# A change to a kernel

A Trainium2 kernel in raw Bass for eight cores. Each change is traced through the code before it is run; then its result is given, and at the end why.

## The inputs

The reference program's inputs, by name, type and shape, before any split over the cores:

~~~text
L0_attn_hidden_states: float32 [1, 1024, 256]
L0_attn_W_qkvz: float32 [256, 12288]
L0_attn_W_ba: float32 [256, 64]
L0_attn_conv_w: float32 [8192, 4]
L0_attn_dt_bias: float32 [32]
L0_attn_A_log: float32 [32]
L0_attn_norm_weight: float32 [128]
L0_attn_W_out: float32 [4096, 256]
L0_ffn_w_router: float32 [256, 16]
L0_ffn_we1: float32 [16, 256, 128]
L0_ffn_we3: float32 [16, 256, 128]
L0_ffn_we2: float32 [16, 128, 256]
L0_ffn_ws1: float32 [256, 512]
L0_ffn_ws3: float32 [256, 512]
L0_ffn_ws2: float32 [512, 256]
L0_c: float32 [1, 256]
L0_wmod: float32 [256, 1536]
~~~

## The kernel

This version passes the check below. Parts that the changes do not touch are left out, as marked.

~~~python
import numpy as np
import concourse.bass as bass
from concourse import mybir
from contextlib import ExitStack
F32 = mybir.dt.float32
F32R = mybir.dt.float32r
ALU = mybir.AluOpType
ACT = mybir.ActivationFunctionType
AX = mybir.AxisListType
CORES = 8
T, D = 1024, 256
C = 128
NC = T // C
OWN = NC - 1
KT = D // 128
NP = 16
NH = 2 * NP
PW = 768
QCOL, KCOL, VCOL, ZCOL = 0, 128, 256, 512
TAPS = 4
QT = C + TAPS - 1
NE, NS, TOPK = 16, 4, 4
NT = NE + NS
HB = 64
BB = 16
QB = 2 * BB
NB = C // BB
UG = 8
NU = 2 * NC
SLOTS = 100
PE_SLOTS = {
# ... lines 32 to 48 left out
ACT_SLOTS = {
# ... lines 50 to 65 left out
DVE_SLOTS = {
# ... lines 67 to 82 left out
POOL_SLOTS = {
# ... lines 84 to 87 left out
SP_SLOTS = {
# ... lines 89 to 94 left out
FIRST = ("gate_rows", "decays_turned", "products_turned", "exps", "decay", "gates", "residual_gates", "softplus", "beta",
         "products", "tables")
def order(slots):
    parts = [(n * SLOTS + at, n, i, name, j) for n in range(NP) for i, (name, ats) in enumerate(slots.items())
             if "@" not in name and (n == 0 or name not in FIRST)
             for j, at in enumerate(slots.get(f"{name}@{n}", ats))]
    return [(n, name, j) for _, n, _, name, j in sorted(parts)]
def history(j):
    return [u for u in range(4 * j, 4 * j + 4) if u % NC != OWN]
A_PARTS, I_PARTS = ("k", "v0", "nk", "kk", "v1", "qz", "kq", "vt"), ("y0", "kt", "u0", "y1", "u1", "z0", "zt", "t1", "g", "xo")
A_BANKS, I_BANKS = 2, 3
NORM = 54
C_ID = 0
C_MASK = C_ID + 4 * 128
C_ONE = C_MASK + QB
C_N = C_ONE + 1
class Count:
    def __init__(self, sem, per):
        self.sem, self.per, self.passed = sem, per, {}
    def need(self, eng, n, k):
        value = n * self.per + k
        if value > self.passed.get(eng, 0):
            eng.wait_ge(self.sem, value)
            self.passed[eng] = value
def adaln_block(nc, x, valid, w_qkvz, w_ba, conv_w, dt_bias, a_log, norm_w, w_out, w_router, we1, we3, we2,
                ws1, ws3, ws2, c_in, wmod, consts, d_alpha, d_last, d_blocks, d_inverses, out):
    ctx = ExitStack()
    with ctx:
        def sb(name, shape, dtype=F32):
            return ctx.enter_context(nc.sbuf_tensor(name, shape, dtype))
        def sem(name):
            return ctx.enter_context(nc.semaphore(name))
        def counted(name, per):
            return Count(sem(name), per)
        cst = sb("cst", [128, C_N])
        h_hi, h_lo = sb("h_hi", [128, KT, T], F32R), sb("h_lo", [128, KT, T], F32R)
        h_own = sb("h_own", [128, KT, QT])
        w_hi, w_lo = sb("w_hi", [128, KT, 3 * 128], F32R), sb("w_lo", [128, KT, 3 * 128], F32R)
# ... lines 133 to 144 left out
        sq_k = sb("sq_k", [128, NC, C])
        lt = sb("lt", [128, NU, C])
        am = [sb(f"am{i}", [128, NU, C]) for i in range(2)]
        amq = [sb(f"amq{i}", [128, 2, C]) for i in range(3)]
        km = sb("km", [128, NU, C])
        vp = [sb(f"vp{i}", [128, NC, 2, C]) for i in range(2)]
        nt = [sb(f"nt{i}", [128, BB, BB]) for i in range(2)]
        xg = [sb(f"xg{i}", [128, BB, BB]) for i in range(2)]
        pg = sb("pg", [128, BB, BB])
        xd = sb("xd", [128, NU, QB])
        xt = sb("xt", [128, NU, HB])
        xc = sb("xc", [128, NU, QB])
        yc = sb("yc", [128, NU, HB])
        xf = sb("xf", [128, NU, C])
        xo = sb("xo", [128, 2, C])
        gk = [sb(f"gk{i}", [128, NU, C]) for i in range(2)]
        st = sb("st", [128, 2, C])
        rr = sb("rr", [128, 2, C])
        uu = sb("uu", [128, 2, C])
        o1 = sb("o1", [128, 2, C])
        o2 = sb("o2", [128, 2, C])
        ogt = sb("ogt", [128, 2, C])
        tab = sb("tab", [128, NP, 3, 2, NC])
        nk = [sb(f"nk{i}", [128, 5, NC]) for i in range(3)]
        sj = sb("sj", [128, 2, NC])
        wl = [sb(f"wl{i}", [128, 2, NC]) for i in range(2)]
        half = sb("half", [128, 2, NC])
        ss = sb("ss", [128, 4, 2])
        nw = sb("nw", [128, 1])
        sm = sb("sm", [128, 128])
        modc = sb("modc", [128, 8])
        shift = sb("shift", [128, KT, NC])
        vld = sb("vld", [128, NC])
        gate = sb("gate", [128, 2, D])
        acc = sb("acc", [128, D])
        acc2 = kT[2][:, 0:2, :].rearrange("p a b -> p (a b)")
        x_own = kT[2][:, 2:4, :].rearrange("p a b -> p (a b)")
        bank = [ctx.enter_context(nc.psum_tensor(f"bank{i}", [128, 512], F32)) for i in range(8)]
        A_RING, I_RING, STEP, OB = bank[0:2], bank[2:5], bank[5:7], bank[7]
        ident = cst[:, C_ID:C_ID + 128]
        ones = cst[:, C_ONE:C_ONE + 1]
        def bc(ap, shape):
            return ap.broadcast_to(shape)
        flags = {}
        def flag(name):
            if name not in flags:
                flags[name] = sem(name)
            return flags[name]
        steps = {}
        def link(eng, name, ins):
            steps[name] = steps.get(name, 0) + 1
            ins.then_inc(flag(name), 1)
            eng.wait_ge(flag(name), steps[name])
        w_in = [counted(f"w_loaded{i}", 16) for i in range(2)]
        cw_in = [counted(f"taps_loaded{i}", 48) for i in range(2)]
        wo_in = [counted(f"wout_loaded{i}", 16) for i in range(3)]
        al_in = counted("decays_loaded", 16)
        split = counted("weights_split", 1)
        hi_ready = counted("weights_rounded", 1)
        full = {part: counted(f"{part}_filled", len(PE_SLOTS[part])) for part in A_PARTS + I_PARTS}
        k_copied, v0_copied, v1_copied = (counted(f"{w}_copied", 2) for w in ("keys", "first_values", "second_values"))
        qz_done = counted("query_and_gate_copied", 1)
        k_tap = counted("key_tap_added", 2)
        v_tap = [counted(f"value_tap_added{h}", 2) for h in range(2)]
        q_tap = counted("query_tap_added", 2)
        k_conv, q_conv, v_conv = (counted("key_conv", 1), counted("query_conv", 1),
                                  [counted(f"value_conv{h}", 1) for h in range(2)])
        k_silu, q_silu = counted("key_silu", 1), counted("query_silu", 1)
        v_silu = [counted(f"value_silu{h}", 1) for h in range(2)]
        sqk_ready, sqq_ready = counted("key_squares", 1), counted("query_squares", 1)
        nk_ready, nq_ready = counted("key_norms", 1), counted("query_norm", 1)
        inv_norm = counted("inverse_norms_ready", 1)
        sj_ready = counted("key_factors_ready", 1)
        wl_ready = counted("key_scales_ready", 1)
        rs_ready = counted("roots_ready", 2)
        lt_ready = counted("decay_products_ready", 4)
        kk_copied = counted("key_products_scaled", 4)
        am_ready = counted("triangles_ready", 2)
        amq_ready = counted("query_products_ready", 1)
        km_done = counted("keys_scaled", 4)
        vp_done = counted("values_scaled", 4)
        blocks_stored, blocks_in = counted("blocks_in_dram", 16 * NB), counted("blocks_loaded", 16)
        base = counted("substitution_steps", 2 * (BB - 1))
        inverses_stored, xd_in = counted("inverses_in_dram", 16), counted("inverses_placed", 16 * NB)
        turned = counted("blocks_turned", 2)
        yc_ready, xc_added, xt_turned, xf_copied = (counted(w, 2) for w in (
            "level0_product", "level0_added", "level0_turned", "level0_copied"))
        y1_done, p_done = counted("level1_product", 2), counted("level1_added", 2)
        z0_done, zt_done, t1_done = (counted(w, 1) for w in ("first_last_product", "both_last_products", "second_added"))
        g_done, xo_done = counted("g_copied", 4), counted("own_inverse_turned", 1)
        ks_full, r_ready = counted("key_state_full", 2 * OWN), counted("r_ready", 2 * OWN)
        gr_full, st_ready = counted("state_step_full", 2 * OWN), counted("state_ready", 2 * OWN)
        qs_full, pu_full, pu_copied = (counted(w, 1) for w in ("query_state_full", "query_u_full", "query_u_copied"))
        o1_ready, o2_ready, og_full, ogt_ready, wo_full, acc_done = (counted(w, 1) for w in (
            "o1_ready", "o2_ready", "o_turned", "o_turned_copied", "out_full", "out_added"))
        acc_half = counted("first_half_added", 1)
        ss_ready, f_step = counted("square_sums", 2), counted("scale_steps", 3)
        drained = {"k": k_copied, "v0": v0_copied, "nk": nk_ready, "kk": kk_copied, "v1": v1_copied, "qz": qz_done,
                   "kq": amq_ready, "vt": vp_done, "y0": yc_ready, "kt": km_done, "u0": xc_added, "y1": y1_done,
                   "u1": p_done, "z0": z0_done, "zt": zt_done, "t1": t1_done, "g": g_done, "xo": xo_done}
        banks, before = {}, {}
        for parts, ring in ((A_PARTS, A_RING), (I_PARTS, I_RING)):
            fills = [fill for fill in order(PE_SLOTS) if fill[1] in parts]
            for i, fill in enumerate(fills):
                banks[fill] = ring[i % len(ring)]
                before[fill] = fills[i - len(ring)] if i >= len(ring) else None
        def bank_of(n, part, j):
            return banks[n, part, j]
# ... lines 253 to 255 left out
        x_v = x.rearrange("(c p) d -> p c d", p=128)
        al_v = d_alpha.rearrange("(g h) c t -> g (h c) t", h=2)
        xs = vT[:, :, :].rearrange("p a (b d) -> p (a b) d", d=D)
        am_flat = [a[:, :, :].rearrange("p u c -> p (u c)") for a in am]
        wmod_sb = am_flat[0][:, 0:KT * 4 * D].rearrange("p (k m) -> p k m", k=KT)
        wgate_sb = am_flat[1][:, 0:KT * 2 * D].rearrange("p (k m) -> p k m", k=KT)
        pre = xt[:, :, :].rearrange("p a b -> p (a b)").rearrange("p (a b) -> p a b", b=128)
        hT = vp[1][:, :, :, :].rearrange("p c a b -> p (c a b)").rearrange("p (k t) -> p k t", k=KT)
        wba_sb = pre[:, 0, :].rearrange("p (k m) -> p k m", k=KT)
        dtb, alg = pre[:, 1, 0:NH], pre[:, 1, NH:2 * NH]
# ... lines 266 to 278 left out
        def flat(t):
            return t[:, :, :].rearrange("p a b -> p (a b)")
        BAB, MODB, GATEB = bank[4], bank[5], bank[6]
        e_w1 = [t.rearrange("p (e k h) -> p e k h", k=KT, h=128) for t in (
            xpad[0][:, 0:T], xpad[1][:, 0:T], flat(lt)[:, 0:T], flat(lt)[:, T:2 * T])]
        e_w3 = [t.rearrange("p (e k h) -> p e k h", k=KT, h=128) for t in (
            flat(km)[:, 0:T], flat(km)[:, T:2 * T], xpad[2][:, 0:T], cacc[1][:, 0:T])]
# ... lines 286 to 290 left out
        HE, QE = NE // 2, NE // 4
        def expert(t):
            if t < NE:
                return e_w1[t // QE][:, t % QE], e_w3[t // QE][:, t % QE], e_w2[t // HE][:, t % HE]
            return s_w1[:, t - NE], s_w3[:, t - NE], s_w2[:, t - NE]
        x2 = o1[:, :, :].rearrange("p a b -> p (a b)")
        h2 = rr
        gT = kT[0][:, 0:4, :]
        sg = kT[0][:, 4:8, :]
        lg = kT[1][:, 0, 0:NE]
        pv = kT[1][:, 1, 0:NE + TOPK]
        rep = kT[1][:, 2, 0:NE + TOPK]
        top = kT[1][:, 3, 0:8]
        cwt = kT[1][:, 4, 0:NT]
        row = kT[1][:, 5, 0:1]
        block = ctx.enter_context(nc.Block())
        @block.sync
        def _(sp):
            sp.dma_start(xs, x_v).then_inc(flag("x_loaded"), 16)
            sp.dma_start(cT, c_in.rearrange("a (k p) -> p (a k)", p=128), allow_slow_non_contiguous=True).then_inc(
                flag("c_loaded"), 16)
            wm_v = wmod.rearrange("(k p) (a m) -> p k a m", p=128, m=D)
            for i, slot in enumerate((0, 1, 3, 4)):
                sp.dma_start(wmod_sb[:, :, i * D:(i + 1) * D], wm_v[:, :, slot, :]).then_inc(flag("wmod_loaded"), 16)
            sp.dma_start(cst[:, :], consts).then_inc(flag("consts_loaded"), 16)
            sp.dma_start(vld[:, :], valid).then_inc(flag("valid_loaded"), 16)
            sp.dma_start(wba_sb, w_ba.rearrange("(k p) m -> p k m", p=128)).then_inc(flag("wba_loaded"), 16)
            sp.dma_start(dtb, bc(dt_bias.unsqueeze(0), [128, NH])).then_inc(flag("gates_loaded"), 16)
            sp.dma_start(alg, bc(a_log.unsqueeze(0), [128, NH])).then_inc(flag("gates_loaded"), 16)
            for i, slot in enumerate((2, 5)):
                sp.dma_start(wgate_sb[:, :, i * D:(i + 1) * D], wm_v[:, :, slot, :]).then_inc(flag("wgate_loaded"), 16)
            sp.dma_start(nw[:, :], norm_w.unsqueeze(1)).then_inc(flag("nw_loaded"), 16)
            def weights(n):
                par = n % 2
                split.need(sp, n - 2, 1)
                full["qz"].need(sp, n - 2, 1)
                sp.dma_start(wq[par][:, :, :], w_v[:, :, n * PW:(n + 1) * PW]).then_inc(w_in[par].sem, 16)
                k_conv.need(sp, n - 2, 1)
                q_conv.need(sp, n - 2, 1)
                v_conv[0].need(sp, n - 2, 1)
                v_conv[1].need(sp, n - 2, 1)
                sp.dma_start(cw[par][:, 0:1, :], cw_v[:, NP + n:NP + n + 1, :]).then_inc(cw_in[par].sem, 16)
                sp.dma_start(cw[par][:, 1:2, :], cw_v[:, n:n + 1, :]).then_inc(cw_in[par].sem, 16)
                sp.dma_start(cw[par][:, 2:4, :], cw_v[:, 2 * (NP + n):2 * (NP + n) + 2, :]).then_inc(cw_in[par].sem, 16)
            def decays(n):
                am_ready.need(sp, n - 1, 2)
                wl_ready.need(sp, n - 1, 1)
                amq_ready.need(sp, n - 1, 1)
                sp.dma_start(lt[:, :, :], bc(al_v[n:n + 1], [128, NU, C])).then_inc(al_in.sem, 16)
            def out_weights(n):
                wo_full.need(sp, n - 3, 1)
                sp.dma_start(wo[n % 3][:, :, :], wo_v[:, 2 * n:2 * n + 2, :]).then_inc(wo_in[n % 3].sem, 16)
            def gather(n):
                am_ready.need(sp, n, 2)
                blocks_in.need(sp, n - 2, 16)
                for b in range(NB):
                    sp.dma_start(d_blocks[n % 2, :, b].rearrange("u i t -> i u t"),
                                 am[n % 2][BB * b:BB * (b + 1), :, BB * b:BB * (b + 1)]).then_inc(blocks_stored.sem, 16)
            def load_blocks(n):
                blocks_stored.need(sp, n, blocks_stored.per)
                base.need(sp, n - 2, base.per)
                sp.dma_start(nt[n % 2][:, :, :].rearrange("p i t -> p (i t)"),
                             d_blocks[n % 2].rearrange("u b i t -> (u b) (i t)")).then_inc(blocks_in.sem, 16)
            def store_inverses(n):
                base.need(sp, n, base.per)
                xd_in.need(sp, n - 2, xd_in.per)
                sp.dma_start(d_inverses[n % 2].rearrange("u b i t -> (u b) (i t)"),
                             xg[n % 2][:, :, :].rearrange("p i t -> p (i t)")).then_inc(inverses_stored.sem, 16)
            def scatter(n):
                inverses_stored.need(sp, n, 16)
                full["u0"].need(sp, n - 1, 2)
                turned.need(sp, n - 1, 2)
                if n == 0:
                    sp.wait_ge(flag("pads_cleared"), 1)
                for b in range(NB):
                    at = BB * (b % 2)
                    sp.dma_start(xd[BB * b:BB * (b + 1), :, at:at + BB],
                                 d_inverses[n % 2, :, b].rearrange("u i t -> i u t")).then_inc(xd_in.sem, 16)
            weights(0)
            weights(1)
            sp.wait_ge(flag("last_ready"), 1)
            sp.dma_start(d_last, last32).then_inc(flag("last_in_dram"), 16)
            sp.wait_ge(flag("decays_ready"), 1)
            sp.dma_start(d_alpha.rearrange("h c t -> h (c t)"),
                         alT.rearrange("h c t -> h (c t)")).then_inc(flag("decays_in_dram"), 16)
            sp.wait_ge(flag("last_in_dram"), 16)
            sp.dma_start(lastb, bc(d_last.rearrange("h c -> (h c)").unsqueeze(0), [128, NH * NC])).then_inc(
                flag("last_spread"), 16)
            sp.wait_ge(flag("decays_in_dram"), 16)
            steps_of = {"weights": weights, "decays": decays, "gather": gather, "blocks_in": load_blocks,
                        "out_weights": out_weights, "blocks_out": store_inverses, "scatter": scatter}
# ... lines 382 to 419 left out
        PE = nc.tensor
        @block.tensor
        def _(pe):
# ... lines 423 to 441 left out
            for c in range(NC):
                for k in range(KT):
                    pe.wait_ge(flag(f"hT_ready{k}"), c + 1)
                for k in range(KT):
                    last = PE.matmul(BAB[:, 64 * c:64 * (c + 1)], hT[:, k, C * c:C * (c + 1)], wba_sb[:, k, :],
                                     start=(k == 0), stop=(k == KT - 1))
            last.then_inc(flag("gates_projected"), 1)
            def fill(n, part, j=0):
                held = before[n, part, j]
                if held is not None:
                    read = drained[held[1]]
                    read.need(pe, held[0], (held[2] + 1) * read.per // full[held[1]].per)
                return bank_of(n, part, j)
            def project(b, col, q):
                parts = [(w, h, k) for w, h in ((w_hi, h_hi), (w_hi, h_lo), (w_lo, h_hi)) for k in range(KT)]
                for i, (w, h, k) in enumerate(parts):
                    last = PE.matmul(b[:, :], w[:, k, col - KCOL:col - KCOL + 128], h[:, k, 512 * q:512 * (q + 1)],
                                     start=(i == 0), stop=(i == len(parts) - 1))
                return last
            def blocks(b, at, g, lhs, rhs, rows=(0, QB, HB, HB + QB), shift=0):
                for i in range(UG):
                    u = UG * g + i
                    for p in rows:
                        last = PE.matmul(b[p + shift:p + shift + QB, at + QB * i:at + QB * (i + 1)], lhs(u, p), rhs(u, p),
                                         start=True, stop=True)
                return last
            def block(t):
                return lambda u, p: t[p:p + QB, u, 0:QB]
            def turned_block(u, p):
                at = QB if p == HB + QB else 0
                return xt[p:p + QB, u, at:at + QB]
            def part(n, name, j):
                keys, a = kT[n % 3], am[n % 2]
                if name == "gate_rows":
                    pe.wait_ge(flag("silu_c_spread"), 1)
                    pe.wait_ge(flag("wgate_loaded"), 32)
                    for j in range(2):
                        for k in range(KT):
                            last = PE.matmul(GATEB[:, D * j:D * (j + 1)], scb[:, k, :],
                                             wgate_sb[:, k, j * D:(j + 1) * D], start=(k == 0), stop=(k == KT - 1))
                    last.then_inc(flag("gate_rows"), 1)
                elif name == "decays_turned":
                    pe.wait_ge(flag("alpha_ready"), 1)
                    pe.wait_ge(flag("b_copied"), 1)
                    pe.wait_ge(flag("mods_stored"), 1)
                    for c in range(NC):
                        last = PE.transpose(bank[4 + c // 4][0:NH, 128 * (c % 4):128 * (c % 4 + 1)],
                                            tmp[3][:, NH * c:NH * (c + 1)], ident)
                    last.then_inc(flag("alpha_turned"), 1)
                elif name == "products_turned":
                    pe.wait_ge(flag("products_ready"), 1)
                    pe.wait_ge(flag("gates_stored"), 1)
                    for c in range(NC):
                        last = PE.transpose(bank[6][:, NH * c:NH * (c + 1)], eT[:, c, :], ident[0:NH, 0:NH])
                    last.then_inc(flag("products_turned"), 1)
                elif name in ("k", "v0", "v1"):
                    b = fill(n, name, j)
                    split.need(pe, n, 1)
                    if n == 0:
                        pe.wait_ge(flag("h_split"), 2)
                    project(b, {"k": KCOL, "v0": VCOL, "v1": VCOL + 128}[name], j).then_inc(full[name].sem, 1)
                elif name == "nk":
                    b = fill(n, name)
                    sqk_ready.need(pe, n, 1)
                    for c in range(NC):
                        last = PE.matmul(b[:, NORM * c:NORM * c + C], sq_k[:, c, :], bc(ones, [128, C]), start=True, stop=True)
                    last.then_inc(full["nk"].sem, 1)
                elif name == "kk":
                    b = fill(n, name, j)
                    k_silu.need(pe, n, 1)
                    for i in range(4):
                        c = 4 * j + i
                        last = PE.matmul(b[:, C * i:C * (i + 1)], keys[:, c, :], keys[:, c, :], start=True, stop=True)
                    last.then_inc(full["kk"].sem, 1)
                elif name == "qz":
                    b = fill(n, name)
                    w_in[n % 2].need(pe, n // 2, 16)
                    for k in range(KT):
                        PE.matmul(b[:, 0:QT], wq[n % 2][:, k, QCOL:QCOL + 128], h_own[:, k, :],
                                  start=(k == 0), stop=(k == KT - 1))
                    for k in range(KT):
                        last = PE.matmul(b[:, 256:512], h_own[:, k, TAPS - 1:QT], wq[n % 2][:, k, ZCOL:ZCOL + D],
                                         start=(k == 0), stop=(k == KT - 1))
                    last.then_inc(full["qz"].sem, 1)
                elif name == "kq":
                    b = fill(n, name)
                    q_silu.need(pe, n, 1)
                    PE.matmul(b[:, 0:C], keys[:, OWN, :], qT[n % 3][:, :], start=True, stop=True)
                    sqq_ready.need(pe, n, 1)
                    PE.matmul(b[:, C:C + 1], sq_q[:, :], ones, start=True, stop=True).then_inc(full["kq"].sem, 1)
                elif name == "vt":
                    b = fill(n, name, j)
                    for h in range(2):
                        v_silu[h].need(pe, n, 1)
                    for i in range(4):
                        c, h = 2 * j + i // 2, i % 2
                        last = PE.transpose(b[:, C * i:C * (i + 1)], vT[:, h, C * c:C * (c + 1)], ident)
                    last.then_inc(full["vt"].sem, 1)
                elif name == "y0":
                    if n == 0:
                        pe.wait_ge(flag("tables_ready"), 1)
                    b = fill(n, name, j)
# ... lines 544 to 547 left out
                elif name == "kt":
                    b = fill(n, name, j)
                    for c in range(4 * j, min(4 * j + 4, OWN)):
                        last = PE.transpose(b[:, C * (c % 4):C * (c % 4 + 1)], keys[:, c, :], ident)
                    last.then_inc(full["kt"].sem, 1)
# ... lines 553 to 664 left out
            def hidden(t):
# ... lines 666 to 670 left out
                if t >= 4:
                    pe.wait_ge(flag("hidden_ready"), t - 3)
                for i, w in enumerate((w1, w3)):
                    for k in range(KT):
                        last = PE.matmul(bank[2 + t % 4][:, 128 * i:128 * (i + 1)], w[:, k, :], h2[:, k, :],
                                         start=(k == 0), stop=(k == KT - 1))
                last.then_inc(flag("hidden_full"), 1)
            def down(t):
                pe.wait_ge(flag("hidden_ready"), t + 1)
                if t >= 2:
                    pe.wait_ge(flag("down_added"), t - 1)
                PE.matmul(bank[6 + t % 2][:, 0:D], gT[:, t % 4, :], expert(t)[2], start=True, stop=True).then_inc(
                    flag("down_full"), 1)
# ... lines 684 to 689 left out
        def _(act):
            A = nc.scalar.activation
# ... lines 692 to 694 left out
            for c in range(NC):
                act.wait_ge(flag("rows_turned0"), KT * (c // 4) + 1)
                A(hT[:, 0, C * c:C * (c + 1)], bank[c // 4][:, C * (c % 4):C * (c % 4 + 1)], ACT.Identity,
                  bias=shift[:, 0, c:c + 1], scale=modc[:, 2:3]).then_inc(flag("hT_ready0"), 1)
            act.wait_ge(flag("hT_ready0"), NC)
            A(h_hi[:, 0, :], hT[:, 0, :], ACT.Copy).then_inc(flag("h_rounded"), 1)
            act.wait_ge(flag("hT_ready1"), NC)
            A(h_own[:, :, :], hT[:, :, T - QT:T], ACT.Copy).then_inc(flag("h_split"), 1)
            def group(g):
                return slice(UG * g, UG * (g + 1))
            def units(b, at, p, size, w):
                return b[p:p + size, at:at + UG * w].rearrange("p (u c) -> p u c", u=UG)
            def filled(n, name, j=0):
                full[name].need(act, n, j + 1)
                return bank_of(n, name, j)
            def part(n, name, j):
# ... lines 711 to 790 left out
                elif name == "kt":
# ... lines 792 to 796 left out
                    b = filled(n, name, q)
                    for c in range(4 * q, min(4 * q + 4, OWN)):
                        last = A(km[:, NC * h + c, :], b[:, C * (c % 4):C * (c % 4 + 1)], ACT.Copy, scale=wl[n % 2][:, h, c:c + 1])
                    last.then_inc(km_done.sem, 1)
# ... lines 801 to 867 left out
        V = nc.vector
        @block.vector
        def _(dve):
            def then(ins):
                link(dve, "dve_step", ins)
            V.memset(half[:, 0, :], 0.5)
            V.memset(half[:, 1, :], -0.5)
            V.memset(nhalf, -0.5)
            for t in xpad:
                V.memset(t[:, 0:3], 0.0)
            V.memset(xf[0:HB, :, HB:C], 0.0)
            for lo in (0, HB):
                V.memset(xf[lo:lo + QB, :, lo + QB:lo + HB], 0.0)
            V.memset(acc[:, :], 0.0)
            V.memset(xd[:, :, :], 0.0)
            then(V.memset(zero32, 0.0))
            V.tensor_copy(half[:, 0, 0:1], half[:, 0, 1:2]).then_inc(flag("pads_cleared"), 1)
            dve.wait_ge(flag("silu_c"), 1)
            V.tensor_copy(scb, bc(scT.unsqueeze(2), [128, KT, 128])).then_inc(flag("silu_c_spread"), 1)
            dve.wait_ge(flag("x_loaded"), 16)
            for c in range(NC):
                last = V.bn_stats(stat[:, c, :], xs[:, c, :])
            then(last)
            for c in range(NC):
                last = V.bn_aggr(mv[:, c, :], stat[:, c, :])
            last.then_inc(flag("variances0"), 1)
            dve.wait_ge(flag("rstd0"), 1)
            dve.wait_ge(flag("variances0"), 1)
            for c in range(NC):
                V.tensor_scalar(xs[:, c, :], xs[:, c, :], mv[:, c, 0:1], rstd[:, c:c + 1], ALU.subtract,
                                ALU.mult).then_inc(flag("rows_normed0"), 1)
            dve.wait_ge(flag("mod_columns"), 1)
            mb = MODB[:, 0:8].rearrange("p (a b) -> p a b", a=4)
            mc = modc[:, :].rearrange("p (a b) -> p a b", a=4)
            V.tensor_copy(mc[:, 0:4:2, :], mb[:, 0:4:2, :])
            then(V.tensor_scalar(mc[:, 1:4:2, :], mb[:, 1:4:2, :], 1.0, None, ALU.add))
            dve.wait_ge(flag("valid_loaded"), 16)
            V.tensor_tensor(shift[:, :, :], bc(modc[:, 0:2].unsqueeze(2), [128, KT, NC]),
                            bc(vld[:, :].unsqueeze(1), [128, KT, NC]), ALU.mult).then_inc(flag("mods_stored"), 1)
            dve.wait_ge(flag("mods_stored"), 1)
            for c in range(NC):
                dve.wait_ge(flag("rows_turned0"), KT * (c // 4) + 2)
                V.tensor_scalar(hT[:, 1, C * c:C * (c + 1)], bank[2 + c // 4][:, C * (c % 4):C * (c % 4 + 1)], modc[:, 3:4],
                                shift[:, 1, c:c + 1], ALU.mult, ALU.add).then_inc(flag("hT_ready1"), 1)
            dve.wait_ge(flag("hT_ready1"), NC)
            dve.wait_ge(flag("nw_loaded"), 16)
            V.tensor_scalar(nw[:, :], nw[:, :], -1.0, None, ALU.mult).then_inc(flag("nw_ready"), 1)
            V.tensor_copy(h_hi[:, 1, :], hT[:, 1, :]).then_inc(flag("own_h_rounded"), 1)
            dve.wait_ge(flag("own_h_rounded"), 1)
            V.tensor_tensor(h_lo[:, 1, :], hT[:, 1, :], h_hi[:, 1, :], ALU.subtract)
            dve.wait_ge(flag("h_rounded"), 1)
            V.tensor_tensor(h_lo[:, 0, :], hT[:, 0, :], h_hi[:, 0, :], ALU.subtract).then_inc(flag("h_split"), 1)
            ba = BAB[:, :].rearrange("p (c g k r) -> p c g k r", c=NC, g=NP, k=2)
            aa, neg, y, gg, bb = tmp[0], tmp[1], tmp[2], tmp[4], tmp[5]
            den, s2 = tmp[1], tmp[4]
            def by_head(t):
                return t.rearrange("p (c g r) -> p c g r", c=NC, g=NP)
            def table(kind):
                return tab[:, :, kind, :, :]
            def heads_first(t):
                return t.rearrange("p (c g r) -> p g r c", c=NC, g=NP)
            def decay_products(n, q):
                al_in.need(dve, n, 16)
                d = lt[:, 4 * q:4 * q + 4, :].rearrange("p a b -> p (a b)")
                V.tensor_tensor_scan(d, d, cst[:, C_ID:C_ID + 512], 0.0, ALU.mult, ALU.add).then_inc(lt_ready.sem, 1)
            def group(g):
                return slice(UG * g, UG * (g + 1))
            def filled(n, name, j=0):
                full[name].need(dve, n, j + 1)
                return bank_of(n, name, j)
            def part(n, name, j):
                norms, taps = nk[n % 3], cw[n % 2]
                if name == "gates":
                    dve.wait_ge(flag("gates_projected"), 1)
                    dve.wait_ge(flag("gates_loaded"), 32)
                    then(V.tensor_copy(by_head(aa), ba[:, :, :, 1, :]))
                    then(V.tensor_tensor(aa.rearrange("p (c h) -> p c h", c=NC), aa.rearrange("p (c h) -> p c h", c=NC),
                                         bc(dtb.unsqueeze(1), [128, NC, NH]), ALU.add))
                    then(V.tensor_scalar(neg, aa, -1.0, None, ALU.mult))
                    V.tensor_tensor(neg, aa, neg, ALU.min).then_inc(flag("neg_abs_ready"), 1)
                    V.tensor_copy(by_head(bb), ba[:, :, :, 0, :]).then_inc(flag("b_copied"), 1)
                elif name == "residual_gates":
                    dve.wait_ge(flag("gate_rows"), 1)
                    g_all = gate[:, :, :].rearrange("p a b -> p (a b)")
                    V.tensor_scalar(sign, GATEB[:, :], 0.0, 2.0, ALU.is_ge, ALU.mult)
                    then(V.tensor_scalar(mag, GATEB[:, :], -1.0, None, ALU.mult))
                    then(V.tensor_tensor(mag, GATEB[:, :], mag, ALU.max))
                    then(V.tensor_scalar(mag, mag, 0.25, None, ALU.max))
                    V.scalar_tensor_tensor(out=g_all, in0=sign, scalar=-1.0, in1=mag, op0=ALU.add,
                                           op1=ALU.mult).then_inc(flag("gates_stored"), 1)
                elif name == "softplus":
                    if j == 0:
                        dve.wait_ge(flag("exp_ready"), 3)
                        then(V.tensor_scalar(den, y, 2.0, None, ALU.add))
                        then(V.reciprocal(den, den))
                        then(V.tensor_tensor(y, y, den, ALU.mult))
                        then(V.tensor_tensor(s2, y, y, ALU.mult))
                    elif j == 1:
                        then(V.tensor_scalar(den, s2, 1.0 / 19, None, ALU.mult))
                        for k in range(8, 0, -1):
                            then(V.scalar_tensor_tensor(out=den, in0=den, scalar=1.0 / (2 * k + 1), in1=s2, op0=ALU.add,
                                                        op1=ALU.mult))
                    else:
                        then(V.scalar_tensor_tensor(out=den, in0=den, scalar=1.0, in1=y, op0=ALU.add, op1=ALU.mult))
                        then(V.tensor_scalar(aa, aa, 0.0, None, ALU.max))
                        then(V.scalar_tensor_tensor(out=aa, in0=den, scalar=2.0, in1=aa, op0=ALU.mult, op1=ALU.add))
                        V.tensor_tensor(gg.rearrange("p (c h) -> p c h", c=NC), aa.rearrange("p (c h) -> p c h", c=NC),
                                        bc(tmp[6][:, 0:NH].unsqueeze(1), [128, NC, NH]), ALU.mult).then_inc(flag("g_ready"), 1)
                elif name == "beta":
                    dve.wait_ge(flag("exp_ready"), 3)
# ... lines 978 to 1011 left out
                elif name == "nk":
# ... lines 1013 to 1020 left out
                    else:
# ... lines 1022 to 1025 left out
                        if n == 0:
                            dve.wait_ge(flag("beta_stored"), 1)
                        V.tensor_tensor(sj[:, :, :], tab[:, n, 2, :, :], bc(norms[:, 2:3, :], [128, 2, NC]),
                                        ALU.mult).then_inc(sj_ready.sem, 1)
                elif name == "decays":
                    decay_products(n, j)
                elif name == "wl":
                    sj_ready.need(dve, n, 1)
                    lt_ready.need(dve, n, 4)
                    km_done.need(dve, n - 2, 4)
                    V.tensor_tensor(wl[n % 2][:, :, :], sj[:, :, :], lt[:, :, C - 1].rearrange("p (h c) -> p h c", h=2),
                                    ALU.mult).then_inc(wl_ready.sem, 1)
                elif name in ("v0_conv", "v1_conv"):
# ... lines 1039 to 1053 left out
                elif name == "kq":
# ... lines 1055 to 1058 left out
                    for h in range(2):
                        last = V.scalar_tensor_tensor(out=amq[n % 3][:, h, :], in0=b[:, 0:C], scalar=sj[:, h, OWN:OWN + 1],
                                                      in1=lt[:, NC * h + OWN, :], op0=ALU.mult, op1=ALU.mult)
                    last.then_inc(amq_ready.sem, 1)
                elif name == "substitute":
# ... lines 1064 to 1071 left out
                    for i in ((1, 2, 3, 4), (5, 6, 7, 8), (9, 10, 11, 12, 13, 14))[j]:
                        rest = [128, i, BB - 1 - i]
                        base.need(dve, n, 2 * i)
                        V.tensor_tensor(pg[:, 0:i, i + 1:BB], bc(inverse[:, 0:i, i:i + 1], rest),
                                        bc(block[:, i:i + 1, i + 1:BB], rest), ALU.mult).then_inc(base.sem, 1)
                        base.need(dve, n, 2 * i + 1)
                        V.tensor_tensor(inverse[:, 0:i, i + 1:BB], inverse[:, 0:i, i + 1:BB], pg[:, 0:i, i + 1:BB],
                                        ALU.subtract).then_inc(base.sem, 1)
                elif name == "turn":
                    xd_in.need(dve, n, xd_in.per)
# ... lines 1082 to 1084 left out
                elif name == "y0":
# ... lines 1086 to 1089 left out
                    V.tensor_tensor(yc[:, group(j), 0:QB], b[:, 0:UG * QB].rearrange("p (u c) -> p u c", u=UG),
                                    bc(cst[:, C_MASK:C_MASK + QB].unsqueeze(1), [128, UG, QB]),
                                    ALU.mult).then_inc(yc_ready.sem, 1)
                elif name == "u0":
# ... lines 1094 to 1126 left out
                elif name == "o1":
                    pu_copied.need(dve, n, 1)
                    qs_full.need(dve, n, 1)
                    for h in range(2):
                        last = V.scalar_tensor_tensor(out=o1[:, h, :], in0=OB[:, 256 + C * h:256 + C * (h + 1)],
                                                      scalar=tab[:, n, 0, h, OWN:OWN + 1], in1=o1[:, h, :],
                                                      op0=ALU.mult, op1=ALU.subtract)
                    last.then_inc(o1_ready.sem, 1)
                elif name == "o2":
# ... lines 1136 to 1160 left out
            dve.wait_ge(flag("rstd1"), 1)
            V.tensor_scalar(x2, acc[:, :], mv[:, 0, 0:1], rstd[:, 0:1], ALU.subtract, ALU.mult).then_inc(
                flag("rows_normed1"), 1)
            dve.wait_ge(flag("logits_full"), 1)
            then(V.tensor_reduce(row, bank[1][:, 0:NE], AX.X, ALU.max))
            V.tensor_tensor(lg, bank[1][:, 0:NE], bc(row, [128, NE]), ALU.subtract).then_inc(flag("logits_shifted"), 1)
            dve.wait_ge(flag("exp_logits"), 1)
            then(V.tensor_reduce(row, pv[:, 0:NE], AX.X, ALU.add))
            then(V.reciprocal(row, row))
            then(V.tensor_tensor(pv[:, 0:NE], pv[:, 0:NE], bc(row, [128, NE]), ALU.mult))
            then(V.max(top, pv[:, 0:NE]))
            V.memset(pv[:, NE:NE + TOPK], -1.0)
            then(V.memset(top[:, TOPK:8], -1.0))
            then(V.match_replace(rep, top, pv, -2.0))
            then(V.scalar_tensor_tensor(out=lg, in0=rep[:, 0:NE], scalar=-1.5, in1=pv[:, 0:NE], op0=ALU.is_lt,
                                        op1=ALU.mult))
            then(V.tensor_reduce(row, lg, AX.X, ALU.add))
            then(V.reciprocal(row, row))
            then(V.tensor_scalar(row, row, TOPK / (TOPK + 1.0), None, ALU.mult))
            V.memset(acc2[:, :], 0.0)
            V.tensor_tensor(cwt[:, 0:NE], lg, bc(row, [128, NE]), ALU.mult)
            then(V.memset(cwt[:, NE:NT], 1.0 / (TOPK + 1.0)))
            for t in range(NT + 2):
                if t < NT:
                    dve.wait_ge(flag("hidden_full"), t + 1)
                    dve.wait_ge(flag("silu_ready"), t + 1)
                    if t >= 4:
                        dve.wait_ge(flag("down_full"), t - 3)
                    V.tensor_tensor(gT[:, t % 4, :], bank[2 + t % 4][:, 128:256], sg[:, t % 4, :], ALU.mult).then_inc(
                        flag("hidden_ready"), 1)
                if t >= 2:
                    dve.wait_ge(flag("down_full"), t - 1)
                    if t >= 3:
                        dve.wait_ge(flag("down_added"), t - 2)
                    V.scalar_tensor_tensor(out=acc2[:, :], in0=bank[6 + t % 2][:, 0:D], scalar=cwt[:, t - 2:t - 1],
                                           in1=acc2[:, :], op0=ALU.mult, op1=ALU.add).then_inc(flag("down_added"), 1)
            dve.wait_ge(flag("down_added"), NT)
            then(V.tensor_tensor(acc2[:, :], acc2[:, :], gate[:, 1, :], ALU.mult))
            V.tensor_tensor(acc2[:, :], acc2[:, :], acc[:, :], ALU.add).then_inc(flag("out_ready"), 1)
        @block.gpsimd
        def _(pool):
            P = nc.gpsimd
            pool.wait_ge(flag("pads_cleared"), 1)
            def rstds(part, count):
                pool.wait_ge(flag(f"variances{part}"), 1)
                link(pool, "pool_step", P.tensor_scalar(rstd[:, 0:count], mv[:, 0:count, 1], 1e-5, None, ALU.add))
                P.tensor_tensor(rstd[:, 0:count], rstd[:, 0:count], nhalf[:, 0:count], ALU.pow).then_inc(
                    flag(f"rstd{part}"), 1)
            rstds(0, NC)
            def part(n, name, j):
                norms = nk[n % 3]
                if name == "split":
                    hi_ready.need(pool, n, 1)
                    P.tensor_tensor(w_lo[:, :, :], wq[n % 2][:, :, KCOL:ZCOL], w_hi[:, :, :], ALU.subtract).then_inc(
                        split.sem, 1)
                elif name == "triangle":
                    lt_ready.need(pool, n, 4)
                    kk_copied.need(pool, n, 2 * j + 2)
                    own = am[n % 2][:, :, :].rearrange("p (h c) i -> p h c i", h=2)[:, :, 4 * j:4 * j + 4, :]
                    decay = lt[:, :, :].rearrange("p (h c) i -> p h c i", h=2)[:, :, 4 * j:4 * j + 4, :]
                    P.tensor_tensor(own, own, decay, ALU.mult).then_inc(am_ready.sem, 1)
                elif name == "roots":
                    nk_ready.need(pool, n, 1)
                    nq_ready.need(pool, n, 1)
                    P.tensor_tensor(norms[:, 3, :], norms[:, 0, :], half[:, 0, :], ALU.pow).then_inc(rs_ready.sem, 1)
                    P.tensor_tensor(norms[:, 4, 0:1], norms[:, 1, 0:1], half[:, 1, 0:1], ALU.pow).then_inc(rs_ready.sem, 1)
                elif name == "scale":
                    total, t1, t2, t3 = (ss[:, k, :] for k in range(4))
                    ss_ready.need(pool, n, 2)
                    rs_ready.need(pool, n, 2)
                    acc_done.need(pool, n - 1, 1)
                    P.tensor_scalar(t1, total, 1.0 / C, 1e-6, ALU.mult, ALU.add).then_inc(f_step.sem, 1)
                    f_step.need(pool, n, 1)
                    P.tensor_tensor(t2, t1, half[:, 1, 0:2], ALU.pow).then_inc(f_step.sem, 1)
                    f_step.need(pool, n, 2)
                    P.tensor_scalar(t3, t2, nk[n % 3][:, 4, 0:1], None, ALU.mult).then_inc(f_step.sem, 1)
            for n, name, j in order(POOL_SLOTS):
                part(n, name, j)
            rstds(1, 1)
_INS = ["L0_attn_W_qkvz", "L0_attn_W_ba", "L0_attn_conv_w", "L0_attn_dt_bias", "L0_attn_A_log",
        "L0_attn_norm_weight", "L0_attn_W_out", "L0_ffn_w_router", "L0_ffn_we1", "L0_ffn_we3", "L0_ffn_we2",
        "L0_ffn_ws1", "L0_ffn_ws3", "L0_ffn_ws2", "L0_c", "L0_wmod"]
def constants():
    c = np.zeros((128, C_N), np.float32)
    c[:, C_ID:C_ID + 512] = np.tile(np.eye(128), (1, 4))
    r, q = np.arange(128)[:, None] % QB, np.arange(QB)[None, :]
    c[:, C_MASK:C_MASK + QB] = -1.0 * (r // BB > q // BB)
    c[:, C_ONE] = 1.0
    return c
def kernel(**inputs):
    import concourse.bacc as _bacc
    from concourse.bass_utils import run_bass_kernel_spmd as _run
    nc = _bacc.Bacc("TRN2", target_bir_lowering=False, num_devices=CORES)
    shared, args = {}, []
    args.append(nc.dram_tensor("in_x", (T, D), F32, kind="ExternalInput").ap())
    args.append(nc.dram_tensor("in_valid", (128, NC), F32, kind="ExternalInput").ap())
    for name in _INS:
        a = np.ascontiguousarray(inputs[name])
        shared[f"in_{name}"] = a
        args.append(nc.dram_tensor(f"in_{name}", a.shape, F32, kind="ExternalInput").ap())
    shared["in_constants"] = constants()
    args.append(nc.dram_tensor("in_constants", (128, C_N), F32, kind="ExternalInput").ap())
    args.append(nc.dram_tensor("decays", (NH, NC, C), F32, kind="Internal").ap())
    args.append(nc.dram_tensor("last_decays", (NH, NC), F32, kind="Internal").ap())
    args.append(nc.dram_tensor("diagonal_blocks", (2, NU, NB, BB, BB), F32, kind="Internal").ap())
    args.append(nc.dram_tensor("block_inverses", (2, NU, NB, BB, BB), F32, kind="Internal").ap())
    args.append(nc.dram_tensor("out_0", (C, D), F32, kind="ExternalOutput").ap())
# ... lines 1268 to 1277 left out
~~~

## The check

Each version is built for the chip and then run in the instruction-level simulator with its race detector on. The run must end, and the outputs must be finite and agree with the reference within bounds. A version can fail by a data race, a semaphore race, a deadlock, NaN or inf, wrong values, a read of memory that it has not written, or a refusal by the build. The simulator fills memory that was never written with NaN and refuses most reads of bytes that still belong to an earlier tile.

## Change 1, to the kernel above

~~~diff
--- before.py
+++ after.py
@@ -198,7 +198,7 @@
         w_in = [counted(f"w_loaded{i}", 16) for i in range(2)]
         cw_in = [counted(f"taps_loaded{i}", 48) for i in range(2)]
         wo_in = [counted(f"wout_loaded{i}", 16) for i in range(3)]
-        al_in = counted("decays_loaded", 16)
+        al_in = counted("decays_loaded", 64)
         split = counted("weights_split", 1)
         hi_ready = counted("weights_rounded", 1)
         full = {part: counted(f"{part}_filled", len(PE_SLOTS[part])) for part in A_PARTS + I_PARTS}
@@ -336,7 +336,9 @@
                 am_ready.need(sp, n - 1, 2)
                 wl_ready.need(sp, n - 1, 1)
                 amq_ready.need(sp, n - 1, 1)
-                sp.dma_start(lt[:, :, :], bc(al_v[n:n + 1], [128, NU, C])).then_inc(al_in.sem, 16)
+                for q in range(4):
+                    sp.dma_start(lt[:, 4 * q:4 * q + 4, :], bc(al_v[n:n + 1, 4 * q:4 * q + 4], [128, 4, C])).then_inc(
+                        al_in.sem, 16)
             def out_weights(n):
                 wo_full.need(sp, n - 3, 1)
                 sp.dma_start(wo[n % 3][:, :, :], wo_v[:, 2 * n:2 * n + 2, :]).then_inc(wo_in[n % 3].sem, 16)
@@ -498,7 +500,7 @@
                     b = fill(n, name, j)
                     split.need(pe, n, 1)
                     if n == 0:
-                        pe.wait_ge(flag("h_split"), 2)
+                        pe.wait_ge(flag("h_split"), 3)
                     project(b, {"k": KCOL, "v0": VCOL, "v1": VCOL + 128}[name], j).then_inc(full[name].sem, 1)
                 elif name == "nk":
                     b = fill(n, name)
@@ -914,9 +916,7 @@
             V.tensor_scalar(nw[:, :], nw[:, :], -1.0, None, ALU.mult).then_inc(flag("nw_ready"), 1)
             V.tensor_copy(h_hi[:, 1, :], hT[:, 1, :]).then_inc(flag("own_h_rounded"), 1)
             dve.wait_ge(flag("own_h_rounded"), 1)
-            V.tensor_tensor(h_lo[:, 1, :], hT[:, 1, :], h_hi[:, 1, :], ALU.subtract)
-            dve.wait_ge(flag("h_rounded"), 1)
-            V.tensor_tensor(h_lo[:, 0, :], hT[:, 0, :], h_hi[:, 0, :], ALU.subtract).then_inc(flag("h_split"), 1)
+            V.tensor_tensor(h_lo[:, 1, :], hT[:, 1, :], h_hi[:, 1, :], ALU.subtract).then_inc(flag("h_split"), 1)
             ba = BAB[:, :].rearrange("p (c g k r) -> p c g k r", c=NC, g=NP, k=2)
             aa, neg, y, gg, bb = tmp[0], tmp[1], tmp[2], tmp[4], tmp[5]
             den, s2 = tmp[1], tmp[4]
@@ -927,7 +927,7 @@
             def heads_first(t):
                 return t.rearrange("p (c g r) -> p g r c", c=NC, g=NP)
             def decay_products(n, q):
-                al_in.need(dve, n, 16)
+                al_in.need(dve, n, 16 * (q + 1))
                 d = lt[:, 4 * q:4 * q + 4, :].rearrange("p a b -> p (a b)")
                 V.tensor_tensor_scan(d, d, cst[:, C_ID:C_ID + 512], 0.0, ALU.mult, ALU.add).then_inc(lt_ready.sem, 1)
             def group(g):
@@ -1207,6 +1207,9 @@
                 P.tensor_tensor(rstd[:, 0:count], rstd[:, 0:count], nhalf[:, 0:count], ALU.pow).then_inc(
                     flag(f"rstd{part}"), 1)
             rstds(0, NC)
+            pool.wait_ge(flag("hT_ready0"), NC)
+            pool.wait_ge(flag("h_rounded"), 1)
+            P.tensor_tensor(h_lo[:, 0, :], hT[:, 0, :], h_hi[:, 0, :], ALU.subtract).then_inc(flag("h_split"), 1)
             def part(n, name, j):
                 norms = nk[n % 3]
                 if name == "split":
~~~

### Trace

1. The diff, hunk by hunk.
 - `al_in = counted("decays_loaded", 64)`: the per-iteration total of one semaphore goes from 16 to 64.
 - `decays(n)`: one DMA into `lt` becomes four, over units 4q to 4q+3, each adding 16 to `al_in.sem`.
 - PE, parts k/v0/v1 at n = 0: the wait on `h_split` goes from 2 to 3.
 - DVE preamble: the subtract into `h_lo[:, 0, :]` and `dve.wait_ge(flag("h_rounded"), 1)` go; the increment of `h_split` moves to the `h_lo[:, 1, :]` subtract.
 - `decay_products(n, q)`: the wait becomes `16 * (q + 1)` beyond n·64.
 - Pool: two waits and the subtract into `h_lo[:, 0, :]`, with an increment of `h_split`, after `rstds(0, NC)`.

2. Shapes of the new DMAs. `al_v` is "(g h) c t -> g (h c) t", so [16, 16, 128]. `al_v[n:n + 1, 4 * q:4 * q + 4]` is [1, 4, 128], broadcast to [128, 4, 128]; the destination `lt[:, 4q:4q+4, :]` is [128, 4, 128]. For q = 0 the units are 0..3, for q = 3 they are 12..15, and NU = 16. The four destinations are disjoint and cover `lt`; the source only repeats, which is allowed on a source. Shapes and bounds hold.

3. Overwriting the old `lt`. The three waits before the loop remain: `am_ready.need(sp, n - 1, 2)`, `wl_ready.need(sp, n - 1, 1)`, `amq_ready.need(sp, n - 1, 1)`. They stand on the SP queue ahead of all four DMAs, so the printed readers of iteration n-1 (triangle, wl, kq) are finished before the first new write. At n = 0 the needs are not positive or are already met, since `need` compares with 0. This write-after-read closes at those lines.

4. Totals on `al_in`. Iteration 0 adds 4·16 = 64, iteration 1 brings 128, iteration 15 brings 1024. The waits at n = 0 are 16, 32, 48, 64; at n = 1 they are 80, 96, 112, 128; at n = 15 they are 976, 992, 1008, 1024. The last wait of each n equals the number of increments issued so far, so no wait is unreachable on count alone.

5. Do two iterations mix on this semaphore? `decays(1)` waits for `am_ready` of iteration 0. Each triangle part has `lt_ready.need(pool, n, 4)`, hence all four scans of iteration 0, hence the wait for 64. So iteration 1's increments cannot appear before iteration 0's full total has been reached and observed. Only the four DMAs inside one iteration are in question.

6. Inside one iteration: what does `al_in.need(dve, n, 16)` at q = 0 prove? The SP queue issues the four `sp.dma_start` calls with no wait between them, all to the same semaphore. The DMA with q = 0 makes 16 increments in all, and so do q = 1, 2 and 3. Nothing ties the first 16 increments to q = 0. The Trainium skill, "DMA: Bandwidth & Descriptors", says completion is not FIFO per issuing engine, that data descriptors carry no barrier across engines, and that when two DMAs in flight share one semaphore a wait for the earlier one can pass because the later one's engine completions fill the count.

7. Is there something that would make the order hold after all? The destination has 128 partitions, but the source's slowest dimension other than 1 depends on how the broadcast is carried. Whichever k results, up to 16 engines take part, each draining its own ring. If one engine is late on its share of q = 0 while the rest have also finished their share of q = 1, the count reaches 16 with part of `lt[:, 0:4, :]` not written. For k < 16 the sequencer also posts 16 - k increments at once for each of the four DMAs, which makes it worse. The values 16, 32 and 48 are each reachable by mixed increments; only 64 is unambiguous. The access behind the wait is `V.tensor_tensor_scan(d, d, ...)`, which reads and rewrites exactly that quarter of `lt`, so an early pass also races with the DMA.

8. Do other printed shared semaphores wait at intermediate values? `cw_in` counts 48 for three DMAs; `blocks_stored` is waited with `blocks_stored.per`; `xd_in` with `xd_in.per`; `gates_loaded` at 32 of 32; `wgate_loaded` at 32 of 32. `w_in` and `cw_in` are split by parity and `wo_in` three ways, one semaphore per slot in flight. These printed waits ask for full totals. The new waits at 16, 32 and 48 of 64 are of a different kind, so step 6 stands. The values in `SP_SLOTS` and `DVE_SLOTS` are left out, but the race does not need them: `decays(n)` issues all four in one loop, and `decays` with j = 0 has only the wait at 16.

9. The `h_split` count. Increments: ACT after copying `h_own`, DVE after `h_lo[:, 1, :]`, Pool after `h_lo[:, 0, :]`: three, one each. PE waits for 3, which needs all of them, so no ambiguity arises. `project` reads `h_hi` and `h_lo`. `h_hi[:, 0]` is written by ACT before `h_rounded`, on which Pool waits; `h_hi[:, 1]` is written by DVE, which waits `own_h_rounded` before its subtract. Both reach PE through `h_split`.

10. The new Pool instruction. Its operands `hT` (a view of `vp[1]`), `h_hi` and `h_lo` are all SBUF, and Pool's `split` already writes `w_lo`, also F32R, from an F32 minus F32R pair. Inputs: `hT[:, 0, :]` after `hT_ready0` reaches NC = 8, `h_hi[:, 0, :]` after `h_rounded`. Both flags come from ACT, which depends on `rstd0` from Pool issued earlier, so no cycle appears. Later writes of `vp[1]` at n = 1 drain "vt", filled by PE after its wait for `h_split` 3, so the Pool read precedes them. The Pool neighbour before it, the `rstd` pow, touches other bytes.

11. The wait removed from DVE on `h_rounded`. DVE no longer reads `h_hi[:, 0, :]` or `hT[:, 0, :]` there. Whether a left-out DVE line relied on it cannot be settled from the printed lines; the printed `vp[1]` path goes through PE.

12. Weighing. The `h_lo` move closes through the three increments and the wait for 3. The fault is in the split load: the first scan of iteration 0 waits for 16 on a semaphore with up to four unordered DMAs outstanding, so its threshold can be met by different increments. This stands for every iteration and does not depend on values. The data race on `lt` is its consequence and ranks behind it. The forecast is that the race detector reports a semaphore race on `decays_loaded`; the remaining doubt is whether the four DMAs from one queue are taken as ordered.

Verdict before the run: it fails with a semaphore race (chance of passing: 8 in 100).

### Result

The version failed with a semaphore race.

~~~text
SemaphoreRace: DVE (I-10930) waits for semaphore $107 decays_loaded >= 16, which can be met by SP (I-81) (incremented it to 16) and also by SP (I-84) (incremented it to 64): on hardware the wait may pass after either.
~~~

## Trying a fix

Step 6 found it: I-10930 is the DVE wait of `decay_products(0, 0)` for 16, SP's I-81 and I-84 the first and last quarter loads. Each load must be issued after the earlier ones' increments; an SP wait supplies that without three more semaphores.

~~~diff
--- before.py
+++ after.py
@@ -338,4 +338,5 @@
                 amq_ready.need(sp, n - 1, 1)
                 for q in range(4):
+                    al_in.need(sp, n, 16 * q)
                     sp.dma_start(lt[:, 4 * q:4 * q + 4, :], bc(al_v[n:n + 1, 4 * q:4 * q + 4], [128, 4, C])).then_inc(
                         al_in.sem, 16)
~~~

Load q is issued only at count 64n + 16q, so its increments follow all those that an earlier scan's wait counts, and that wait has one meaning. SP waits only for loads already issued, so no cycle appears, and no semaphore is added. The loads no longer overlap one another, but each scan may still start on its quarter. The remaining risk is a hidden fault of the moved `h_lo` subtract, through a left-out line. Chance of passing: 87 in 100.

The patched version passed the check.

The run confirms that the semaphore race is gone; the patched version was not run on a chip. The patch cures the fault but adds more order than needed: the four loads no longer overlap, and SP's later queue entries wait behind the first three. "Each load must be issued after the earlier ones' increments" is too strong, since a separate semaphore for each load would do. No run tested the `h_lo` move alone.

## Why change 1 failed

The rule is in the message and in the Trainium skill's "DMA: Bandwidth & Descriptors": DMAs from one queue need not complete in FIFO order, and two in flight on one semaphore can fill each other's count. Before the change, one DMA per iteration with a wait for its full 16 protected the scans.

A chip is exposed to harm (not run): the wait could pass before units 0 to 3 have landed, and the first scan could then read stale bytes and have its in-place result overwritten.

The trace in hindsight. Step 6 decided it, with step 7 adding that only 64 is unambiguous. Step 11 says "Whether a left-out DVE line relied on it cannot be settled"; the patched version leaves that wait out as well and passes, so the check shows no fault there. Step 8 overreaches in a detail: it lists `cw_in` and `wo_in` beside printed waits, but no wait on either is printed. Step 12's doubt, whether four DMAs of one queue count as ordered, is settled: here, with no wait between them, they do not. The trace ranked a data race on `lt` as the consequence; the patched version passes with neither race reported.

To carry over. When one DMA is split into several on one semaphore, check every wait below the sum of the increments in flight: on trn2 such a value does not say which DMA has landed, even from one issuing queue.
